# A change to a kernel

A Trainium2 kernel in Tile. Each change is traced through the code before it is run; then its result is given, and at the end why.

## The inputs

From the reference program:

~~~python
kernel_name = 'mk_decoder_postln_d1_seqx_r4_93de76'
~~~

The reference program's inputs, by name, type and shape:

~~~text
x: float32 [8, 256, 512]
ctx_2048: float32 [8, 256, 512]
L0_attn_Wq: float32 [512, 512]
L0_attn_Wk: float32 [512, 512]
L0_attn_Wv: float32 [512, 512]
L0_attn_Wo: float32 [512, 512]
L0_attn_Wdown: float32 [32, 32]
L0_attn_Wup: float32 [32, 32]
L0_xattn_decay: float32 [1, 16, 1]
L0_ffn_gate_cp: float32 [8134]
L0_ffn_up_cp: float32 [8134]
L0_ffn_down_cp: float32 [8134]
~~~

## The kernel

This version passes the check below.

~~~python
from contextlib import ExitStack
import numpy as np
import concourse.bass as bass
import concourse.tile as tile
from concourse import mybir
from concourse.masks import make_identity
from concourse._compat import with_exitstack
F32 = mybir.dt.float32
U32 = mybir.dt.uint32
AF = mybir.ActivationFunctionType
ALU = mybir.AluOpType
AX = mybir.AxisListType
PSUM = bass.MemoryType.PSUM
P = 128
B, T, D = 8, 256, 512
NH, DH = 16, 32
NT = B * T
DC = D // P
INTER = 2048
NCTRL = INTER * D * 10 // 1289
EPS = 1e-5
GT = 512
NG = NT // GT
TC = GT // P
ND = 4
NTILE = INTER // P
NSUM = 8
NSEG = 4
ROT = 244
WIN = 11
STEP, SPAN = 8, 129
RAW = 4 * WIN
K2 = 64
CH = 64
BASE = (
    (0, 0, 0, 0),
    (1, 1, 2, 1),
    (3, 3, 4, 4),
    (5, 5, 6, 6),
    (7, 7, 8, 8),
    (9, 9, 10, 9),
    (12, 11, 12, 11),
    (13, 13, 13, 13),
)
ALONE = (1070, 1135, 1477, 2003, 2025, 2047)
F32_MAX = float(np.finfo(np.float32).max)
def ffn_plan():
    n = INTER * D
    t = np.linspace(0.0, NCTRL - 1.0, n, dtype=np.float64)
    step = (NCTRL - 1.0) / (n - 1.0)
    period = (n - 1.0) / (NCTRL - 1.0)
    piece = np.clip(np.floor(t).astype(np.int64), 0, NCTRL - 2)
    first = (-(float(INTER) * np.arange(D))) % period
    first[first == 0] = period
    order = np.roll(np.argsort(first, kind="stable"), -ROT)
    outs, bounds = [], []
    exact = np.full(INTER, -1)
    for d in range(ND):
        rows = order[d * P : (d + 1) * P]
        lead = first[rows[0]]
        at = first[rows] + np.where(first[rows] < lead - 1e-9, period, 0.0)
        wins = []
        for j in range(-1, 18):
            b = np.clip(np.ceil(at + period * j - 1e-9).astype(int), 0, INTER)
            if b.max() > 0 and b.min() < INTER:
                wins.append((b.min(), b.max()))
                exact[b.min() : b.max()] = d
        outs.append(rows)
        bounds.append(wins)
    copies, perm = [], []
    for d in range(ND):
        todo = sorted(int(h) for h in outs[d])
        runs = []
        for r in range(26):
            m = [h for h in todo if h % 26 == r]
            while m:
                c = 1
                while c < len(m) and m[c] == m[0] + 26 * c:
                    c += 1
                runs.append((m[0], c))
                m = m[c:]
        runs.sort(key=lambda x: (x[1], x[0] // 26, x[0]))
        while runs:
            h0, c = runs.pop(0)
            best = []
            for nxt in [x for x in runs if x[1] == c]:
                dr, chain = nxt[0] - h0, [nxt]
                while (h0 + dr * (len(chain) + 1), c) in runs:
                    chain.append((h0 + dr * (len(chain) + 1), c))
                if len(chain) > len(best):
                    best = chain
            for x in best:
                runs.remove(x)
            dr = best[0][0] - h0 if best else 0
            copies.append((len(perm), h0, len(best) + 1, dr, c))
            for a in range(len(best) + 1):
                perm += [h0 + dr * a + 26 * m for m in range(c)]
        outs[d] = np.array(perm[d * P :])
    kg = piece.reshape(INTER, D)
    knots = [np.flatnonzero(np.diff(kg[i])) + 1 for i in range(INTER)]
    lows = [min(max(STEP * t - 1, 0), SPAN - WIN) for t in range(NTILE)]
    lows = [[a + SPAN * s for s in range(4)] for a in lows]
    may = [[t for t in range(NTILE) if all(any(a <= b <= a + WIN for a in lows[t]) for b in k)] for k in knots]
    segs = []
    for wins in bounds:
        edges = [0] + [x for w in wins for x in w] + [INTER]
        segs.append([(edges[2 * s], edges[2 * s + 1]) for s in range(len(wins) + 1)])
    seg_of = [
        np.array([next(s for s, (a, b) in enumerate(segs[d] + [(0, INTER)]) if a <= i < b) for i in range(INTER)])
        for d in range(ND)
    ]
    def covers(u, d):
        return range(BASE[u][d], BASE[u][d] + NSEG - (u == 0))
    def sums_for(i, d):
        if i in ALONE:
            return [0]
        return [u for u in range(NSUM) if all(e == d or seg_of[e][i] in covers(u, e) for e in range(ND))]
    room = P // ND // NSUM
    held = {(t, d, u): [] for t in range(NTILE) for d in range(ND) for u in range(NSUM)}
    choices = [
        [(t, d, u) for t in may[i] for d in ((exact[i],) if exact[i] >= 0 else range(ND)) for u in sums_for(i, d)]
        for i in range(INTER)
    ]
    def place(i, seen):
        for k in choices[i]:
            if k in seen:
                continue
            seen.add(k)
            if len(held[k]) < room:
                held[k].append(i)
                return True
            for other in list(held[k]):
                if any(k2 not in seen for k2 in choices[other]):
                    held[k].remove(other)
                    if place(other, seen):
                        held[k].append(i)
                        return True
                    held[k].append(other)
        return False
    for i in sorted(range(INTER), key=lambda i: len(choices[i])):
        assert place(i, set())
    def nodes(a, b):
        x = np.arange(a, b, dtype=np.float64)
        if b - a <= 4:
            at = np.concatenate([x, np.full(4 - len(x), float(a))])
            return at, np.eye(max(len(x), 1), 4)[: len(x)]
        at = (a + b - 1) / 2.0 - (b - 1 - a) / 2.0 * np.cos(np.pi * (np.arange(4) + 0.5) / 4)
        f = np.ones((len(x), 4))
        for k in range(4):
            for m in range(4):
                if m != k:
                    f[:, k] *= (x - at[m]) / (at[k] - at[m])
        return at, f
    def taps(sample, k):
        f = sample * step - k
        b = np.stack(
            [
                -0.5 * f + f**2 - 0.5 * f**3,
                1.0 - 2.5 * f**2 + 1.5 * f**3,
                0.5 * f + 2.0 * f**2 - 1.5 * f**3,
                -0.5 * f**2 + 0.5 * f**3,
            ]
        )
        return b, np.stack([np.clip(k + a, 0, NCTRL - 1) for a in (-1, 0, 1, 2)])
    parts = [
        np.array([sorted(held[t, d, u])[m] for d in range(ND) for m in range(room) for u in range(NSUM)])
        for t in range(NTILE)
    ]
    up_b = np.zeros((4, P, INTER // 2))
    up_i = np.zeros((4, P, INTER // 2), np.int64)
    mom = np.zeros((P, DC, 2, 64))
    for t in range(NTILE):
        places = [(np.arange(WIN)[:, None] + np.array(lows[t], dtype=np.float64)).reshape(-1)]
        inside = []
        edges = [0] + [x for a in lows[t] for x in (a, min(a + WIN, D))] + [D]
        for s in range(5):
            a, b = edges[2 * s], edges[2 * s + 1]
            inside.append(min(a, D - 1))
            at = np.full(4, float(inside[-1]))
            if b > a:
                at, f = nodes(a, b)
                for c in (s - 1, s):
                    lo, hi = max(a, c * P), min(b, (c + 1) * P)
                    if 0 <= c < DC and lo < hi:
                        mom[lo - c * P : hi - c * P, c, s - c, t :: NTILE] = f[lo - a : hi - a]
                assert a >= (s - 1) * P and b <= (s + 1) * P
            places.append(at)
        places = np.concatenate(places)
        rows = parts[t][None, :]
        within = np.concatenate([np.minimum(places[:RAW], D - 1).astype(int), np.repeat(inside, 4)])[:, None]
        b, i = taps(rows * D + places[:, None], piece[rows * D + within])
        b = b * (places < D)[None, :, None]
        at = slice(t % 2 * K2, (t % 2 + 1) * K2), slice(t // 2 * P, (t // 2 + 1) * P)
        up_b[:, at[0], at[1]], up_i[:, at[0], at[1]] = b, i
    fact = [[nodes(a, b) if b > a else (np.full(4, float(min(a, INTER - 1))), None) for a, b in s] for s in segs]
    dn_b = np.zeros((4, P, (NTILE + ND) * P))
    dn_i = np.zeros((4, P, (NTILE + ND) * P), np.int64)
    sums = np.zeros((P, NTILE, K2))
    alone = {}
    for t in range(NTILE):
        rows = parts[t]
        for d in range(ND):
            q = slice(d * 32, (d + 1) * 32)
            sample = outs[d][None, :] * INTER + rows[q, None]
            dn_b[:, q, t * P : (t + 1) * P], dn_i[:, q, t * P : (t + 1) * P] = taps(sample, piece[sample])
        for p, i in enumerate(rows):
            u = p % NSUM
            r = t % NSUM + NSUM * (p // NSUM)
            for d in range(ND):
                if d == p // 32:
                    continue
                s = seg_of[d][i]
                if i in ALONE:
                    free = [s for s in range(NSEG) if s not in covers(0, d) or segs[d][s][0] == segs[d][s][1]]
                    taken = alone.setdefault(d, [])
                    taken.append(i)
                    x = free[(len(taken) - 1) // 4] * 4 + (len(taken) - 1) % 4
                    sums[r, t // NSUM * NSUM + u, x * ND + d] = 1.0
                else:
                    x = (s - BASE[u][d]) * 4 + np.arange(4)
                    sums[r, t // NSUM * NSUM + u, x * ND + d] = fact[d][s][1][i - segs[d][s][0]]
    for u in range(NSUM):
        for d in range(ND):
            col = slice((NTILE + d) * P, (NTILE + d + 1) * P)
            for s in range(NSEG):
                a, b = segs[d][BASE[u][d] + s]
                at, inner = fact[d][BASE[u][d] + s][0], np.full(4, min(a, INTER - 1))
                if u == 0 and (s not in covers(0, d) or a == b):
                    at, inner = np.zeros(4), np.zeros(4, np.int64)
                    for k in range(min(4, len(alone[d]))):
                        at[k] = inner[k] = alone[d].pop(0)
                r = ((u % 2 * 16 + s * 4 + np.arange(4)) * 4 + u // 2)[:, None]
                c = np.arange(col.start, col.stop)[None, :]
                inner = piece[outs[d][None, :] * INTER + inner[:, None]]
                dn_b[:, r, c], dn_i[:, r, c] = taps(outs[d][None, :] * INTER + at[:, None], inner)
    assert not any(alone.values())
    return lows, mom, up_b, up_i, dn_b, dn_i, sums, copies, perm
def chunked(*parts):
    return np.ascontiguousarray(np.stack([a.reshape(4, P, -1, CH).transpose(2, 1, 0, 3) for a in parts], 2))
def blocks(a):
    o = np.zeros((P, P), np.float32)
    for j in range(0, P, DH):
        o[j : j + DH, j : j + DH] = a
    return o
class Ordered:
    class Engine:
        def __init__(self, tc, engine):
            self.tc, self.engine = tc, engine
        def __getattr__(self, name):
            f = getattr(self.engine, name)
            return lambda *a, **k: self.tc.keep_in_program_order(f(*a, **k))
    def __init__(self, tc):
        for name in ("tensor", "vector", "scalar", "gpsimd", "sync"):
            setattr(self, name, self.Engine(tc, getattr(tc.nc, name)))
@with_exitstack
def decoder_kernel(ctx: ExitStack, tc: tile.TileContext, x, xT, ctxT, wq, wkT, wvT, woT, wdownT, wup, decay, up_taps, down_taps, mom_f, sum_f, out, plan):
    nc = tc.nc
    scale = 1.0 / float(np.sqrt(DH))
    lows, copies = plan
    const = ctx.enter_context(tc.tile_pool(name="const", bufs=1, side="left"))
    small = ctx.enter_context(tc.tile_pool(name="small", bufs=4, side="left"))
    rows = ctx.enter_context(tc.tile_pool(name="rows", bufs=6, side="left"))
    ps_big = ctx.enter_context(tc.tile_pool(name="ps_big", bufs=4, space=PSUM))
    ps_mm = ctx.enter_context(tc.tile_pool(name="ps_mm", bufs=4, space=PSUM))
    ident = const.tile([P, P], F32, name="ident")
    make_identity(nc, ident)
    neghalf = const.tile([P, 4], F32, name="neghalf")
    nc.gpsimd.memset(neghalf, -0.5)
    x2 = const.tile([P, NT // P, D], F32, name="x2")
    wg = const.tile([P, INTER // 2], F32, name="wg")
    wu = const.tile([P, INTER // 2], F32, name="wu")
    wd = const.tile([P, (NTILE + ND) * P], F32, name="wd")
    done = ExitStack()
    last = done.enter_context(tc.tile_pool(name="last", bufs=1, side="right"))
    mid = ExitStack()
    att = mid.enter_context(tc.tile_pool(name="att", bufs=1, side="right"))
    first = ExitStack()
    early = first.enter_context(tc.tile_pool(name="early", bufs=1, side="right"))
    nc = Ordered(tc)
    units, chains = [], []
    def slot():
        for c in list(chains):
            if next(c, c) is c:
                chains.remove(c)
    def fill(n):
        for i in range(n):
            if units:
                next(units[0][1])
                units[0][2] -= 1
                if not units[0][2]:
                    units.pop(0)
            if i % 2:
                slot()
                some_taps()
    def norm_plain(h, s, o, other=None):
        nm = small.tile([P, 1], F32, tag="nm", name="nm")
        nc.vector.tensor_scalar(nm, s, -1.0 / D, None, ALU.mult)
        yield
        ss = small.tile([P, 1], F32, tag="ss", name="ss")
        nc.scalar.activation(o if other is None else other, h, AF.Square, bias=nm, accum_out=ss)
        yield
        va = small.tile([P, 1], F32, tag="va", name="va")
        nc.gpsimd.tensor_scalar(va, ss, 1.0 / D, EPS, ALU.mult, ALU.add)
        rs = small.tile([P, 1], F32, tag="rs", name="rs")
        nc.gpsimd.tensor_tensor(rs, va, neghalf[:, 0:1], ALU.pow)
        yield
        nc.vector.tensor_scalar(o, h, nm, rs, ALU.add, ALU.mult)
    def norm_wide(h, s, o):
        nm = small.tile([P, 1], F32, tag="nm", name="nm")
        nc.vector.tensor_scalar(nm, s, -1.0 / D, None, ALU.mult)
        mx = small.tile([P, 1], F32, tag="mx", name="mx")
        nc.vector.tensor_reduce(mx, h, AX.X, ALU.max, apply_absolute_value=True)
        yield
        nc.vector.tensor_scalar(mx, mx, 1.0, None, ALU.max)
        c = small.tile([P, 1], F32, tag="c", name="c")
        nc.vector.reciprocal(c, mx)
        nmc = small.tile([P, 1], F32, tag="nmc", name="nmc")
        nc.vector.tensor_tensor(nmc, nm, c, ALU.mult)
        ce = small.tile([P, 1], F32, tag="ce", name="ce")
        nc.vector.tensor_scalar(ce, c, c, EPS, ALU.mult, ALU.mult)
        t = small.tile([P, 1], F32, tag="t", name="t")
        nc.vector.tensor_scalar(t, mx, 2.0**-70, None, ALU.mult)
        yield
        ss = small.tile([P, 1], F32, tag="ss", name="ss")
        nc.scalar.activation(o, h, AF.Square, bias=nmc, scale=c, accum_out=ss)
        yield
        va = small.tile([P, 1], F32, tag="va", name="va")
        nc.vector.tensor_scalar(va, ss, 1.0 / D, ce, ALU.mult, ALU.add)
        rs = small.tile([P, 1], F32, tag="rs", name="rs")
        nc.gpsimd.tensor_tensor(rs, va, neghalf[:, 0:1], ALU.pow)
        tt = small.tile([P, 1], F32, tag="tt", name="tt")
        nc.vector.tensor_scalar(tt, t, t, ss, ALU.mult, ALU.mult)
        ok = small.tile([P, 1], F32, tag="ok", name="ok")
        nc.vector.tensor_scalar(ok, tt, F32_MAX * 2.0**-140, c, ALU.is_le, ALU.mult)
        yield
        rc = small.tile([P, 1], F32, tag="rc", name="rc")
        nc.vector.tensor_tensor(rc, rs, ok, ALU.mult)
        nc.vector.tensor_scalar(o, h, nm, rc, ALU.add, ALU.mult)
    folded, qkvs, rs, sums, xs, yTs = {}, {}, {}, {}, {}, {}
    def taps():
        todo = [(up_taps, s, (wg, wu)) for s in range(INTER // 2 // CH)]
        todo += [(down_taps, s, (wd,)) for s in range(wd.shape[1] // CH)]
        loaded = []
        for at in range(len(todo) + 1):
            if at < len(todo):
                src, s, ws = todo[at]
                c = att.tile([P, 3, 4, CH], F32, tag="taps", name="taps", bufs=2)
                nc.sync.dma_start(out=c[:, : len(ws) + 1], in_=src[s])
                loaded.append(c)
            if at:
                _, s, ws = todo[at - 1]
                c = loaded.pop(0)
                for j, w in enumerate(ws):
                    c4 = c[:, j + 1]
                    nc.gpsimd.tensor_tensor(c4, c4, c[:, 0], ALU.mult)
                    nc.gpsimd.tensor_tensor(c4[:, 0:2, :], c4[:, 0:2, :], c4[:, 2:4, :], ALU.add)
                    nc.gpsimd.tensor_tensor(w[:, s * CH : (s + 1) * CH], c4[:, 0, :], c4[:, 1, :], ALU.add)
            yield
    def some_taps():
        made[0] += 0.62
        while made[0] >= 1:
            made[0] -= 1
            next(weights, None)
    weights, made = taps(), [0]
    def group_tiles(g):
        pool, tag = (att, "odd") if g % 2 else (early, "even")
        return [pool.tile([P, DC, GT], F32, tag=f"{n}_{tag}", name=f"{n}_g") for n in "qkv"]
    def load_x(g):
        xT_g = early.tile([P, DC, GT], F32, tag="xT", name="xT_g")
        nc.sync.dma_start(out=xT_g, in_=xT[:, g * GT : (g + 1) * GT].rearrange("(c p) t -> p c t", p=P))
        return xT_g
    def evict_qkv(g, name, m, ps):
        o = qkvs[g]["qkv".index(name)][:, m, :]
        if name == "q":
            nc.scalar.mul(o, ps, scale)
        elif name == "k":
            nc.vector.tensor_copy(o, ps)
        else:
            nc.scalar.copy(o, ps)
    def project(g, name, m, xT_g):
        ps = ps_mm.tile([P, GT], F32, tag="mm", name=f"ps_{name}")
        for c in range(DC):
            if name == "v":
                lhsT, rhs = xT_g[:, c, m * P : (m + 1) * P], folded[name][:, c, :]
            else:
                lhsT, rhs = folded[name][:, c, m * P : (m + 1) * P], xT_g[:, c, :]
            nc.tensor.matmul(ps, lhsT=lhsT, rhs=rhs, start=(c == 0), stop=(c == DC - 1))
            if c < DC - 1:
                yield
        evict_qkv(g, name, m, ps)
        yield
    def projections(g, xT_g):
        qkvs[g] = group_tiles(g)
        return [[name, project(g, name, m, xT_g), DC] for name in "qkv" for m in range(DC)]
    def recur(n):
        r = last.tile([P, DC, T], F32, tag="r", name="r", bufs=2)
        nc.sync.dma_start(out=r, in_=ctxT[:, n * T : (n + 1) * T].rearrange("(c p) t -> p c t", p=P))
        rs[n] = r
        yield
        yield
        nc.gpsimd.tensor_tensor(r, r, r, ALU.mult)
        yield
        yield
        for ch in range(DC):
            nc.vector.tensor_tensor_scan(
                r[:, ch, :], dec[:, ch : ch + 1].to_broadcast([P, T]), r[:, ch, :], 0.0, ALU.mult, ALU.add
            )
            yield
    def scores(s):
        g, bb, quad = steps[s]
        qT, kT, _ = qkvs[g]
        t0 = bb * T
        sc = [ps_big.tile([P, 2, T], F32, tag="big", name="sc") for _ in range(4)]
        for qc in range(2):
            for j in range(4):
                at = slice(j * DH, (j + 1) * DH)
                nc.tensor.matmul(
                    sc[j][:, qc, :],
                    lhsT=qT[at, quad, t0 + qc * P : t0 + (qc + 1) * P],
                    rhs=kT[at, quad, t0 : t0 + T],
                    start=True,
                    stop=True,
                )
        return sc
    def exponentials(s, j, sc):
        g, bb, quad = steps[s]
        n = g * 2 + bb
        if n not in sums:
            sums[n] = small.tile([P, 2, NH], F32, tag="sums", name="sums")
        h = quad * 4 + j
        nmax = small.tile([P, 2], F32, tag="nmax", name="nmax")
        nc.vector.tensor_reduce(nmax, sc, AX.X, ALU.max, negate=True)
        e = att.tile([P, 2, T], F32, tag="e", name="e", bufs=6)
        for qc in range(2):
            nc.scalar.activation(
                e[:, qc, :], sc[:, qc, :], AF.Exp, bias=nmax[:, qc : qc + 1], accum_out=sums[n][:, qc, h : h + 1]
            )
        return e
    def transposed(e):
        tr = ps_mm.tile([P, 2, T], F32, tag="mm", name="tr_e")
        for kc in range(2):
            for qc in range(2):
                nc.tensor.transpose(tr[:, kc, qc * P : (qc + 1) * P], e[:, qc, kc * P : (kc + 1) * P], ident)
        return tr
    def evicted(tr, copy):
        eT = att.tile([P, 2, T], F32, tag="eT", name="eT", bufs=4)
        copy(eT, tr)
        return eT
    def weighted(s, eTs, av):
        g, bb, quad = steps[s]
        v_g = qkvs[g][2]
        for kc in range(2):
            for j in range(4):
                h = quad * 4 + j
                nc.tensor.matmul(
                    av[j * DH : (j + 1) * DH, quad % 2, :],
                    lhsT=v_g[:, bb * 2 + kc, h * DH : (h + 1) * DH],
                    rhs=eTs[j][:, kc, :],
                    start=(kc == 0),
                    stop=(kc == 1),
                )
    def load_rows(n):
        xs[n] = []
        for qc in range(2):
            x_t = rows.tile([P, D], F32, tag="row", name="x_t")
            r0 = (n * 2 + qc) * P
            nc.sync.dma_start(out=x_t, in_=x[r0 : r0 + P, :])
            xs[n].append(x_t)
    def output(n, qc):
        ps = ps_mm.tile([P, D], F32, tag="mm", name="ps_o")
        for c in range(DC):
            nc.tensor.matmul(
                ps,
                lhsT=yTs[n][c // 2][:, c % 2, qc * P : (qc + 1) * P],
                rhs=w_o[:, c, :],
                start=(c == 0),
                stop=(c == DC - 1),
            )
            if c < DC - 1:
                yield
        h1 = rows.tile([P, D], F32, tag="row", name="h1")
        s1 = small.tile([P, 1], F32, tag="s1", name="s1")
        nc.vector.scalar_tensor_tensor(h1, ps, 1.0, xs[n][qc], ALU.mult, ALU.add, accum_out=s1)
        chains.append(norms(n, qc, h1, s1))
        yield
    def norms(n, qc, h1, s1):
        x1 = rows.tile([P, D], F32, tag="row", name="x1")
        yield from norm_plain(h1, s1, x1)
        tr = ps_mm.tile([P, D], F32, tag="mm", name="tr_r")
        for c in range(DC):
            nc.tensor.transpose(tr[:, c * P : (c + 1) * P], rs[n][:, c, qc * P : (qc + 1) * P], ident)
        yield
        h2 = rows.tile([P, D], F32, tag="row", name="h2")
        s2 = small.tile([P, 1], F32, tag="s2", name="s2")
        nc.vector.scalar_tensor_tensor(h2, tr, 1.0, x1, ALU.add, ALU.mult, accum_out=s2)
        yield from norm_wide(h2, s2, x2[:, n * 2 + qc, :])
    bd_down = early.tile([P, P], F32, name="bd_down")
    bd_up = early.tile([P, P], F32, name="bd_up")
    dec = const.tile([P, DC], F32, name="dec")
    bd_qk = early.tile([P, P], F32, name="bd_qk")
    bd_vo = early.tile([P, P], F32, name="bd_vo")
    w_q = early.tile([P, DC, D], F32, name="w_q")
    w_k = early.tile([P, DC, D], F32, name="w_k")
    w_v = early.tile([P, DC, D], F32, name="w_v")
    w_o = last.tile([P, DC, D], F32, name="w_o")
    folded.update(q=w_q, k=w_k, v=w_v)
    xT_g = early.tile([P, DC, GT], F32, tag="xT", name="xT_g")
    for c in range(DC):
        nc.sync.dma_start(out=w_k[:, c, :], in_=wkT[c * P : (c + 1) * P, :])
        nc.scalar.dma_start(out=xT_g[:, c, :], in_=xT[c * P : (c + 1) * P, 0:GT])
    nc.scalar.dma_start(out=bd_down, in_=wdownT)
    nc.scalar.dma_start(out=bd_up, in_=wup)
    nc.scalar.dma_start(out=dec, in_=decay)
    raw_q = att.tile([P, DC, D], F32, tag="q_odd", name="raw_q")
    nc.sync.dma_start(out=raw_q, in_=wq.rearrange("(c p) i -> p c i", p=P))
    nc.sync.dma_start(out=w_v, in_=wvT.rearrange("(c p) i -> p c i", p=P))
    raw_o = att.tile([P, DC, D], F32, tag="k_odd", name="raw_o")
    nc.sync.dma_start(out=raw_o, in_=woT.rearrange("(c p) i -> p c i", p=P))
    idle = rows.tile([P, D], F32, tag="row", name="idle")
    nc.vector.memset(idle, 1.0)
    ps = ps_mm.tile([P, D], F32, tag="mm", name="ps_idle")
    for n in (D, D, D // 2):
        nc.tensor.matmul(ps[:, :n], lhsT=idle[:, :P], rhs=idle[:, :n], start=True, stop=True)
    NQ = NH // 4
    steps = [(g, bb, quad) for g in range(NG) for bb in range(GT // T) for quad in range(NQ)]
    qkvs[0] = group_tiles(0)
    ks = [ps_big.tile([P, GT], F32, tag="big", name="ps_k0") for _ in range(DC)]
    for c in range(DC):
        for m in range(DC):
            nc.tensor.matmul(
                ks[m], lhsT=w_k[:, c, m * P : (m + 1) * P], rhs=xT_g[:, c, :], start=(c == 0), stop=(c == DC - 1)
            )
    ps = ps_mm.tile([P, 2, P], F32, tag="mm", name="ps_bd")
    nc.tensor.matmul(ps[:, 0, :], lhsT=bd_down, rhs=bd_down, start=True, stop=True)
    nc.tensor.matmul(ps[:, 1, :], lhsT=bd_up, rhs=bd_down, start=True, stop=True)
    nc.vector.tensor_copy(bd_qk, ps[:, 0, :])
    nc.scalar.copy(bd_vo, ps[:, 1, :])
    for m in range(DC):
        evict_qkv(0, "k", m, ks[m])
    for m in range(DC):
        ps = ps_mm.tile([P, D], F32, tag="mm", name="ps_wq")
        for o in range(DC):
            nc.tensor.matmul(
                ps[:, o * P : (o + 1) * P], lhsT=raw_q[:, o, m * P : (m + 1) * P], rhs=bd_qk, start=True, stop=True
            )
        (nc.vector.tensor_copy if m % 2 else nc.scalar.copy)(w_q[:, m, :], ps)
    for name in "qv":
        for m in range(DC):
            for _ in project(0, name, m, xT_g):
                pass
    xT_g = load_x(1)
    chains.append(recur(0))
    sc = scores(0)
    es = [exponentials(0, j, sc[j]) for j in range(4)]
    for m in range(DC):
        ps = ps_mm.tile([P, D], F32, tag="mm", name="ps_wo")
        nc.tensor.matmul(ps, lhsT=bd_vo, rhs=raw_o[:, m, :], start=True, stop=True)
        (nc.vector.tensor_copy if m % 2 else nc.scalar.copy)(w_o[:, m, :], ps)
    slot()
    ffn = {}
    def open_inputs():
        pool = ctx.enter_context(tc.tile_pool(name="inputs", bufs=1, side="left"))
        ffn["pool"] = pool
        ffn["mom"] = mid.enter_context(tc.tile_pool(name="mom", bufs=1, side="right"))
        ffn["dram"] = ctx.enter_context(tc.tile_pool(name="dram", bufs=2, space=bass.MemoryType.DRAM))
        ffn["mf"] = pool.tile([P, DC, 2, K2], F32, name="mf")
        nc.sync.dma_start(out=ffn["mf"], in_=mom_f)
    xgs, reads = {}, []
    def windows(xd, xt, xg):
        past = SPAN * ND - D
        nc.sync.dma_start(out=xd[4 * (SPAN - past) + 3 :: 4, :], in_=xt[:past, 0, :])
        for h, odd, n, j0 in ((0, 0, NTILE // 2 - 1, 1), (1, NTILE - 1, NTILE // 2 - 1, 0)):
            for t, m, j in ((odd, 1, odd // 2), (2 * j0 + h, n, j0)):
                step = 4 * (lows[t + 2][0] - lows[t][0]) if m > 1 else 0
                from_ = bass.AP(xd.tensor, xd.offset + 4 * lows[t][0] * GT, [[GT, RAW], [step * GT, m], [1, GT]])
                nc.sync.dma_start(out=xg[h * K2 : h * K2 + RAW, j : j + m, :], in_=from_)
    def moments(md, xg):
        for h in range(2):
            to = h * K2 + RAW
            from_ = bass.AP(md.tensor, md.offset + h * GT, [[NTILE * GT, 20], [2 * GT, NTILE // 2], [1, GT]])
            nc.sync.dma_start(out=xg[to : to + 20], in_=from_)
    def inputs(b):
        pool, mf = ffn["pool"], ffn["mf"]
        xt = pool.tile([P, DC, GT], F32, tag="x2T", name="x2T")
        xd = ffn["dram"].tile([4 * SPAN, GT], F32, tag="xd", name="xd")
        md = ffn["dram"].tile([1, 20 * NTILE, GT], F32, tag="md", name="md")
        xg = pool.tile([P, NTILE // 2, GT], F32, tag="xg", name="xg", bufs=2)
        xgs[b] = xg
        for c in range(DC):
            tr = ps_mm.tile([P, GT], F32, tag="mm", name="tr_x2")
            for t in range(TC):
                nc.tensor.transpose(tr[:, t * P : (t + 1) * P], x2[:, b * TC + t, c * P : (c + 1) * P], ident)
            (nc.vector.tensor_copy if c % 2 else nc.scalar.copy)(xt[:, c, :], tr)
            nc.gpsimd.dma_start(out=xd[c : 4 * (P - 1 - c) + c + 1 : 4, :], in_=xt[c:, c, :])
            if c:
                row = 4 * (SPAN - c) + c - 1
                nc.sync.dma_start(out=xd[row : row + 4 * c - 3 : 4, :], in_=xt[:c, c, :])
            yield
        if b > 1:
            reads.append(lambda: windows(xd, xt, xg))
        else:
            windows(xd, xt, xg)
        mo = ffn["mom"].tile([P, ND, GT], F32, tag="fin", name="mom")
        ps = {}
        for c in range(DC):
            for s in (c, c + 1):
                if s // 2 not in ps:
                    ps[s // 2] = ps_mm.tile([P, GT], F32, tag="mm", name="ps_mom")
                at = slice(s % 2 * K2, (s % 2 + 1) * K2)
                nc.tensor.matmul(
                    ps[s // 2][at, :],
                    lhsT=mf[:, c, s - c, :],
                    rhs=xt[:, c, :],
                    start=(s == c + 1 or c == 0),
                    stop=(s == c or c == DC - 1),
                )
            if c == 1:
                nc.vector.tensor_copy(mo[:, 0, :], ps[0])
            if c == DC - 1:
                nc.vector.tensor_copy(mo[:, 1, :], ps[1])
                nc.scalar.copy(mo[:K2, 2, :], ps[2][:K2, :])
                nc.gpsimd.dma_start(out=md[:, : 2 * P].rearrange("h (c p) t -> (h p) c t", p=P), in_=mo[:, :2, :])
                nc.gpsimd.dma_start(out=md[0, 2 * P :], in_=mo[:K2, 2, :])
                if b > 1:
                    reads.append(lambda: moments(md, xg))
                else:
                    moments(md, xg)
            yield
    pending = None
    for s, (g, bb, quad) in enumerate(steps):
        n = g * 2 + bb
        if quad == 0 and bb == 0:
            if g + 1 < NG:
                units += projections(g + 1, xT_g)
            else:
                first.close()
                open_inputs()
                units += [["i", inputs(0), 2 * DC], ["i", inputs(1), 2 * DC]]
        if quad == 0 and n:
            load_rows(n - 1)
            o = [["o", output(n - 1, qc), DC] for qc in range(2)]
            if bb and g + 1 < NG:
                units[1:1] = o[:1]
                units.append(o[1])
            else:
                units[1:1] = o
            chains.append(recur(n))
        more = s + 1 < len(steps)
        if more and steps[s + 1][0] != g:
            while any(u[0] != "o" for u in units):
                fill(4)
            if g + 2 < NG:
                xT_g = load_x(g + 2)
        if more:
            sc = scores(s + 1)
        after = []
        def ahead(j):
            if more:
                after.append(exponentials(s + 1, j, sc[j]))
        if quad % 2:
            rec = small.tile([P, 2, 8], F32, tag="rec", name="rec")
            nc.vector.reciprocal(rec, sums[n][:, :, quad // 2 * 8 : quad // 2 * 8 + 8])
            wide = att.tile([P, 2, 8, DH], F32, tag="wide", name="wide")
            nc.vector.tensor_copy(wide, rec.unsqueeze(3).to_broadcast([P, 2, 8, DH]))
        tr0 = transposed(es[0])
        ahead(0)
        eTs = [evicted(tr0, nc.vector.tensor_copy)]
        tr1 = transposed(es[1])
        tr2 = transposed(es[2])
        if pending is not None:
            y, av = pending
            nc.vector.tensor_tensor(y, av, y, ALU.mult)
            pending = None
        eTs.append(evicted(tr1, nc.scalar.copy))
        ahead(1)
        eTs.append(evicted(tr2, nc.vector.tensor_copy))
        fill(2)
        tr3 = transposed(es[3])
        ahead(2)
        eTs.append(evicted(tr3, nc.scalar.copy))
        ahead(3)
        fill(6 if g + 1 < NG else 2)
        if quad % 2:
            tr = ps_mm.tile([P, 2, T], F32, tag="mm", name="tr_rec")
            for q in range(2):
                for qc in range(2):
                    nc.tensor.transpose(
                        tr[:, q, qc * P : (qc + 1) * P],
                        wide[:, qc, q * 4 : q * 4 + 4, :].rearrange("p h r -> p (h r)"),
                        ident,
                    )
            y = last.tile([P, 2, T], F32, tag="yT", name="yT", bufs=4)
            nc.scalar.copy(y, tr)
            yTs.setdefault(n, []).append(y)
        else:
            av = ps_mm.tile([P, 2, T], F32, tag="mm", name="av")
        weighted(s, eTs, av)
        if quad % 2:
            pending = y, av
        es = after
    y, av = pending
    nc.vector.tensor_tensor(y, av, y, ALU.mult)
    nc.scalar.activation(neghalf[:, 3:4], neghalf[:, 2:3], AF.Silu)
    for _ in weights:
        pass
    mid.close()
    load_rows(NG * 2 - 1)
    units += [["o", output(NG * 2 - 1, qc), DC] for qc in range(2)]
    work = ctx.enter_context(tc.tile_pool(name="work", bufs=2, side="left"))
    sf = work.tile([P, NTILE, K2], F32, name="sf", bufs=1)
    nc.sync.dma_start(out=sf, in_=sum_f)
    made[0] = -1e9
    inters, ys, sorted_, xps, nats = {}, {}, {}, {}, {}
    def gate_up(b, j):
        pgs, pus = [], []
        for w, pool, tag, to in ((wg, ps_mm, "mm", pgs), (wu, ps_big, "big", pus)):
            for h in range(2):
                at = slice(h * K2, (h + 1) * K2)
                ps = pool.tile([P, GT], F32, tag=tag, name="pg" if w is wg else "pu")
                nc.tensor.matmul(ps, lhsT=w[at, j * P : (j + 1) * P], rhs=xgs[b][at, j, :], start=True, stop=True)
                to.append(ps)
        for h in range(2):
            sg = work.tile([P, GT], F32, tag="sg", name="sg")
            nc.scalar.activation(sg, pgs[h], AF.Silu)
            inter = work.tile([P, GT], F32, tag="inter", name="inter", bufs=NTILE)
            nc.vector.tensor_tensor(inter, pus[h], sg, ALU.mult)
            inters[b, 2 * j + h] = inter
    def gather(b, t):
        g, r = t // NSUM, t % NSUM
        if not r:
            nats[b, g] = work.tile([P, NSUM, GT], F32, tag=f"nat{g}", name="nat", bufs=1)
        nc.sync.dma_start(out=nats[b, g][r::NSUM], in_=inters[b, t])
    def exact(b, t):
        if t == 0:
            ys[b] = [ps_big.tile([P, GT], F32, tag="big", name=f"y{d}") for d in range(ND)]
        for d in range(ND):
            q = slice(d * 32, (d + 1) * 32)
            nc.tensor.matmul(
                ys[b][d], lhsT=wd[q, t * P : (t + 1) * P], rhs=inters[b, t][q, :], start=(t == 0), stop=False
            )
    def into_sums(b, v):
        if v == 0:
            sorted_[b] = late.tile([P, ND, GT], F32, tag="fin", name="fin")
        acc = ps_mm.tile([P, GT], F32, tag="mm", name="ps_s")
        for g in range(NTILE // NSUM):
            for a in range(2):
                u = 2 * v + a
                nc.tensor.matmul(
                    acc[a * K2 : (a + 1) * K2, :],
                    lhsT=sf[:, g * NSUM + u, :],
                    rhs=nats[b, g][:, u, :],
                    start=(g == 0),
                    stop=(g == NTILE // NSUM - 1),
                )
        o = work.tile([P, GT], F32, tag="inter", name="sum", bufs=NTILE)
        (nc.vector.tensor_copy if v % 2 else nc.scalar.copy)(o, acc)
        nc.gpsimd.dma_start(out=sorted_[b][v::ND], in_=o)
    def finish(b):
        y = late.tile([P, ND, GT], F32, tag="ys", name="ys")
        for d in range(ND):
            nc.tensor.matmul(
                ys[b][d],
                lhsT=wd[:, (NTILE + d) * P : (NTILE + d + 1) * P],
                rhs=sorted_[b][:, d, :],
                start=False,
                stop=True,
            )
            (nc.vector.tensor_copy if d % 2 else nc.scalar.copy)(y[:, d, :], ys[b][d])
        ys[b] = y
    def outcome(b, t):
        tr = ps_mm.tile([P, D], F32, tag="mm", name="tr_y")
        for d in range(ND):
            nc.tensor.transpose(tr[:, d * P : (d + 1) * P], ys[b][:, d, t * P : (t + 1) * P], ident)
        yield
        h3 = rows.tile([P, D], F32, tag="row", name="h3")
        s3 = small.tile([P, 1], F32, tag="s3", name="s3")
        nc.vector.scalar_tensor_tensor(h3, tr, 1.0, xps[b][:, t, :], ALU.mult, ALU.add, accum_out=s3)
        yield from norm_plain(h3, s3, h3, tr)
        r0 = (b * TC + t) * P
        nc.sync.dma_start(out=out[r0 : r0 + P, :], in_=h3)
    def residual(b):
        xp = late.tile([P, TC, D], F32, tag="x2p", name="x2p")
        xps[b] = xp
        i = 0
        for at, h0, n, dr, m in copies:
            for a in range(n):
                nc.gpsimd.tensor_copy(
                    xp[:, :, at + a * m : at + (a + 1) * m],
                    x2[:, b * TC : (b + 1) * TC, h0 + dr * a : h0 + dr * a + 26 * (m - 1) + 1 : 26],
                )
                i += 1
                if i % 6 == 0:
                    yield
    def settle():
        while chains:
            slot()
    for b in range(NG):
        if 0 < b < NG - 1:
            units.append(["i", inputs(b + 1), 2 * DC])
            fill(DC)
        for j in range(NTILE // 2):
            gate_up(b, j)
            gather(b, 2 * j)
            gather(b, 2 * j + 1)
            if b:
                slot()
            if b and j == 2:
                fill(DC)
        if b == 0:
            fill(2 * DC)
        while reads:
            reads.pop(0)()
        for t in range(NTILE):
            exact(b, t)
            if b and t == 0:
                chains += [outcome(b - 1, c) for c in range(TC)]
            slot()
            if b == 0 and t < 5:
                slot()
            if b == 0 and t == 4:
                settle()
                done.close()
                late = ffn["mom"] = ctx.enter_context(tc.tile_pool(name="late", bufs=1, side="right"))
            if t == 7:
                settle()
                chains.append(residual(b))
                for v in range(NSUM // 2):
                    into_sums(b, v)
        assert not units
        finish(b)
    chains += [outcome(NG - 1, t) for t in range(TC)]
    settle()
    mid.close()
def kernel(
    x,
    ctx_2048,
    L0_attn_Wq,
    L0_attn_Wk,
    L0_attn_Wv,
    L0_attn_Wo,
    L0_attn_Wdown,
    L0_attn_Wup,
    L0_xattn_decay,
    L0_ffn_gate_cp,
    L0_ffn_up_cp,
    L0_ffn_down_cp,
):
    import concourse.bacc as bacc
    from concourse.bass_utils import run_bass_kernel_spmd
    x = np.asarray(x).reshape(NT, D)
    lows, mom, up_b, up_i, dn_b, dn_i, sums, copies, perm = ffn_plan()
    pad = np.zeros((4, P, -dn_b.shape[2] % CH))
    dn_b, dn_i = np.concatenate([dn_b, pad], 2), np.concatenate([dn_i, pad.astype(np.int64)], 2)
    ins = {
        "x": x,
        "xT": x.T,
        "ctxT": np.asarray(ctx_2048).reshape(NT, D).T,
        "wq": L0_attn_Wq,
        "wkT": np.asarray(L0_attn_Wk).T,
        "wvT": np.asarray(L0_attn_Wv).T,
        "woT": np.asarray(L0_attn_Wo).T,
        "wdownT": blocks(np.asarray(L0_attn_Wdown).T),
        "wup": blocks(L0_attn_Wup),
        "decay": np.repeat(np.asarray(L0_xattn_decay).reshape(NH), DH).reshape(DC, P).T,
        "up_taps": chunked(up_b.astype(np.float32), np.asarray(L0_ffn_gate_cp)[up_i], np.asarray(L0_ffn_up_cp)[up_i]),
        "down_taps": chunked(dn_b.astype(np.float32), np.asarray(L0_ffn_down_cp)[dn_i]),
        "mom_f": mom.astype(np.float32),
        "sum_f": sums.astype(np.float32),
    }
    nc = bacc.Bacc("TRN2", target_bir_lowering=False, num_devices=1)
    arrays, args = {}, []
    for name, a in ins.items():
        a = np.ascontiguousarray(a)
        arrays[f"in_{name}"] = a
        args.append(nc.dram_tensor(f"in_{name}", a.shape, mybir.dt.from_np(a.dtype), kind="ExternalInput").ap())
    args.append(nc.dram_tensor("out_0", (NT, D), F32, kind="ExternalOutput").ap())
    with tile.TileContext(nc) as tc:
        decoder_kernel(tc, *args, (lows, copies))
    r = run_bass_kernel_spmd(nc, [arrays], core_ids=[0])
    return r.results[0]["out_0"][:, np.argsort(perm)].reshape(B, T, D)
~~~

## The check

Each version is built for the chip and then run in the instruction-level simulator with its race detector on. The run must end, and the outputs must be finite and agree with the reference within bounds. A version can fail by a data race, a semaphore race, a deadlock, NaN or inf, wrong values, a read of memory that it has not written, or a refusal by the build. The simulator fills memory that was never written with NaN and refuses most reads of bytes that still belong to an earlier tile. Tile gives a tile its slot at its first write; tiles of one tag take their slots in the order in which the code first writes them, while other ready work may be reordered; a deadlock over slots is found when the kernel is built.

## Change 1, to the kernel above

~~~diff
--- before.py
+++ after.py
@@ -260,8 +260,9 @@
     const = ctx.enter_context(tc.tile_pool(name="const", bufs=1, side="left"))
     small = ctx.enter_context(tc.tile_pool(name="small", bufs=4, side="left"))
     rows = ctx.enter_context(tc.tile_pool(name="rows", bufs=6, side="left"))
-    ps_big = ctx.enter_context(tc.tile_pool(name="ps_big", bufs=4, space=PSUM))
     ps_mm = ctx.enter_context(tc.tile_pool(name="ps_mm", bufs=4, space=PSUM))
+    scored = ExitStack()
+    ps_big = scored.enter_context(tc.tile_pool(name="ps_big", bufs=4, space=PSUM))
     ident = const.tile([P, P], F32, name="ident")
     make_identity(nc, ident)
     neghalf = const.tile([P, 4], F32, name="neghalf")
@@ -706,17 +707,21 @@
     mid.close()
     load_rows(NG * 2 - 1)
     units += [["o", output(NG * 2 - 1, qc), DC] for qc in range(2)]
+    scored.close()
+    ps_big = ctx.enter_context(tc.tile_pool(name="ps_four", bufs=1, space=PSUM))
     work = ctx.enter_context(tc.tile_pool(name="work", bufs=2, side="left"))
     sf = work.tile([P, NTILE, K2], F32, name="sf", bufs=1)
     nc.sync.dma_start(out=sf, in_=sum_f)
     made[0] = -1e9
-    inters, ys, sorted_, xps, nats = {}, {}, {}, {}, {}
+    inters, ys, sorted_, xps, nats, late_chains, ups = {}, {}, {}, {}, {}, [], {}
     def gate_up(b, j):
         pgs, pus = [], []
-        for w, pool, tag, to in ((wg, ps_mm, "mm", pgs), (wu, ps_big, "big", pus)):
+        if not j:
+            ups[b] = ps_big.tile([P, 4, GT], F32, tag="big4", name="pu")
+        for w, to in ((wg, pgs), (wu, pus)):
             for h in range(2):
                 at = slice(h * K2, (h + 1) * K2)
-                ps = pool.tile([P, GT], F32, tag=tag, name="pg" if w is wg else "pu")
+                ps = ps_mm.tile([P, GT], F32, tag="mm", name="pg") if w is wg else ups[b][:, j % 2 * 2 + h, :]
                 nc.tensor.matmul(ps, lhsT=w[at, j * P : (j + 1) * P], rhs=xgs[b][at, j, :], start=True, stop=True)
                 to.append(ps)
         for h in range(2):
@@ -732,12 +737,17 @@
         nc.sync.dma_start(out=nats[b, g][r::NSUM], in_=inters[b, t])
     def exact(b, t):
         if t == 0:
-            ys[b] = [ps_big.tile([P, GT], F32, tag="big", name=f"y{d}") for d in range(ND)]
-        for d in range(ND):
-            q = slice(d * 32, (d + 1) * 32)
-            nc.tensor.matmul(
-                ys[b][d], lhsT=wd[q, t * P : (t + 1) * P], rhs=inters[b, t][q, :], start=(t == 0), stop=False
-            )
+            ys[b] = ps_big.tile([P, ND, TC, P], F32, tag="big4", name="y")
+        for c in range(TC):
+            for d in range(ND):
+                q = slice(d * 32, (d + 1) * 32)
+                nc.tensor.matmul(
+                    ys[b][:, d, c, :],
+                    lhsT=inters[b, t][q, c * P : (c + 1) * P],
+                    rhs=wd[q, t * P : (t + 1) * P],
+                    start=(t == 0 and c == 0),
+                    stop=(t == NTILE - 1 and c == TC - 1),
+                )
     def into_sums(b, v):
         if v == 0:
             sorted_[b] = late.tile([P, ND, GT], F32, tag="fin", name="fin")
@@ -756,27 +766,31 @@
         (nc.vector.tensor_copy if v % 2 else nc.scalar.copy)(o, acc)
         nc.gpsimd.dma_start(out=sorted_[b][v::ND], in_=o)
     def finish(b):
-        y = late.tile([P, ND, GT], F32, tag="ys", name="ys")
+        new = [outcome(b, c) for c in range(TC)]
+        for _ in range(2):
+            for chain in new:
+                next(chain)
+        late_chains.extend(new)
+    def outcome(b, c):
+        h3 = rows.tile([P, D], F32, tag="row", name="h3")
+        h, x2p = (a.rearrange("p (d o) -> p d o", d=ND) for a in (h3, xps[b][:, c, :]))
+        nc.vector.scalar_tensor_tensor(h, ys[b][:, :, c, :], 1.0, x2p, ALU.mult, ALU.add)
+        yield
+        acc = ps_mm.tile([P, D], F32, tag="mm", name="ps_c")
         for d in range(ND):
             nc.tensor.matmul(
-                ys[b][d],
-                lhsT=wd[:, (NTILE + d) * P : (NTILE + d + 1) * P],
-                rhs=sorted_[b][:, d, :],
-                start=False,
+                acc[:, d * P : (d + 1) * P],
+                lhsT=sorted_[b][:, d, c * P : (c + 1) * P],
+                rhs=wd[:, (NTILE + d) * P : (NTILE + d + 1) * P],
+                start=True,
                 stop=True,
             )
-            (nc.vector.tensor_copy if d % 2 else nc.scalar.copy)(y[:, d, :], ys[b][d])
-        ys[b] = y
-    def outcome(b, t):
-        tr = ps_mm.tile([P, D], F32, tag="mm", name="tr_y")
-        for d in range(ND):
-            nc.tensor.transpose(tr[:, d * P : (d + 1) * P], ys[b][:, d, t * P : (t + 1) * P], ident)
-        yield
-        h3 = rows.tile([P, D], F32, tag="row", name="h3")
         s3 = small.tile([P, 1], F32, tag="s3", name="s3")
-        nc.vector.scalar_tensor_tensor(h3, tr, 1.0, xps[b][:, t, :], ALU.mult, ALU.add, accum_out=s3)
-        yield from norm_plain(h3, s3, h3, tr)
-        r0 = (b * TC + t) * P
+        nc.vector.scalar_tensor_tensor(h3, acc, 1.0, h3, ALU.mult, ALU.add, accum_out=s3)
+        yield
+        o = work.tile([P, D], F32, tag="o", name="o", bufs=2)
+        yield from norm_plain(h3, s3, h3, o)
+        r0 = (b * TC + c) * P
         nc.sync.dma_start(out=out[r0 : r0 + P, :], in_=h3)
     def residual(b):
         xp = late.tile([P, TC, D], F32, tag="x2p", name="x2p")
@@ -803,6 +817,8 @@
             gather(b, 2 * j)
             gather(b, 2 * j + 1)
             if b:
+                if late_chains:
+                    chains.append(late_chains.pop(0))
                 slot()
             if b and j == 2:
                 fill(DC)
@@ -812,8 +828,6 @@
             reads.pop(0)()
         for t in range(NTILE):
             exact(b, t)
-            if b and t == 0:
-                chains += [outcome(b - 1, c) for c in range(TC)]
             slot()
             if b == 0 and t < 5:
                 slot()
@@ -827,8 +841,9 @@
                 for v in range(NSUM // 2):
                     into_sums(b, v)
         assert not units
+        settle()
         finish(b)
-    chains += [outcome(NG - 1, t) for t in range(TC)]
+    chains += late_chains
     settle()
     mid.close()
 def kernel(
~~~

### Trace

1. The hunks, in order.
- Hunk 1: `ps_big` moves after `ps_mm` and into its own stack `scored`, so it can be closed early. Still 4 + 4 banks.
- Hunk 2: `scored.close()`, then the new PSUM pool `ps_four` (bufs=1) under the name `ps_big`. `gate_up` writes the up products into `ups[b]`, `[P, 4, GT]` fp32, tag `big4`, at slice `j % 2 * 2 + h`.
- Hunk 3: `exact` writes `ys[b]`, `[P, ND, TC, P]`, tag `big4`, with operands swapped and new start/stop flags.
- Hunk 4: `finish` only starts four `outcome` chains. `outcome` reads `ys[b][:, :, c, :]` on VectorE, runs four matmuls into `acc` (tag `mm`), and uses the new `work` tile `o` (bufs=2). The SBUF tile `ys` in `late` and the transposes go.
- Hunk 5: one late chain joins `chains` per `j`.
- Hunks 6 and 7: the old start of the chains goes, `settle()` comes before `finish(b)`, and the tail adds `late_chains`.

2. Does PSUM fit? `ps_mm` holds 4 banks. `big4` is 4 × 512 × 4 = 8192 bytes per partition, 4 banks, for both shapes. After `scored.close()` the total is 8 banks. `ps_big` was opened last among the PSUM pools, so it closes in stack order. Its last tiles are the `sc` of step 31, made while s = 30; `scores` is not called after the loop. `gate_up` and `exact` look up `ps_big` when called, so they see `ps_four`. It fits exactly.

3. Does the single `big4` slot deadlock? The write order is `ups[0]`, `ys[0]`, `ups[1]`, `ys[1]`, and so on. The last reader of `ups[b]` is `tensor_tensor(inter, pus[h], sg, ...)` at j = 7, which is traced before `exact(b, 0)`. The readers of `ys[b]` are the four first `scalar_tensor_tensor` calls, traced in the first `next` round of `finish(b)`, before `gate_up(b + 1, 0)`. They need four `row` slots and `xps[b]`. After `settle()` every earlier `row` tile has all its accessors traced, so 4 of the 6 slots come free. No cycle forms.

4. Banks of `ups[b]`. j = 0 writes banks 0 and 1, j = 1 banks 2 and 3, j = 2 banks 0 and 1 again, j = 7 banks 2 and 3. The halves h = 0 and h = 1 take operands from partitions 0–63 and 64–127, which are different row tiles. The Trainium skill, in "PSUM — Partial Sum Buffer", says different row tiles must not write one bank at the same time. Here h picks the bank, so bank parity equals row tile. The rewrite at j + 2 follows the VectorE read at j through the tile's write-after-read dependency. Each matmul has `start=True, stop=True` over 512 columns, one bank.

5. Banks of `ys[b]`. Index d steps 512 fp32, so bank d holds `ys[b][:, d]`, and c picks columns c·128 to c·128 + 127. Both operands start at partition 32d with K = 32; M = 128 and N = 128. Row tile d only ever writes bank d. The handover between `ups` and `ys` passes through VectorE reads and the slot release. The full-height matmul that the old `finish` put on these banks now goes to `acc` in `ps_mm`, so no second tiling mode writes them.

6. Do the flags accumulate correctly? The same skill page states that a first matmul clears the written-bits of the whole bank on the quadrants it writes, and that a later matmul without the flag overwrites where the bit is clear and adds where it is set. It also names this idiom: the flag only on the first matmul in the bank, with disjoint columns.
- t = 0, c = 0: `start=True` for each d clears bank d on all four quadrants (M = 128) and writes columns 0–127.
- t = 0, c = 1 to 3: the bits are clear, so the old `ups` data is overwritten.
- t = 7 and t = 15: all bits are set, so every matmul adds.
- `stop` falls on t = 15, c = 3, the last write to each bank.

Nothing else writes these banks in between, since `into_sums` uses `ps_mm`. The page warns that a second first matmul would clear an open group; there is one per bank per b. The reads in `finish` come after the stop.

7. Are the values the same? The old code formed `y_d[o, tok] = Σ_q wd[q, o] · inter[q, tok]` and transposed it to `[tok, d·128 + o]`. The new code forms `inter[q, c-block].T @ wd[q]`, which is `[tok, o]` directly. The view `p (d o) -> p d o` puts it at column d·128 + o of `h3` and of `xps[b][:, c, :]`. The sums part is `sorted_[b][:, d, c-block].T @ wd[:, (NTILE + d) block]`, also `[tok, o]`, written to `acc[:, d·128:]`. The four `start=True` matmuls share one bank, nothing accumulates there, and a start clears only bits. `h3 = acc + h3` with `accum_out=s3` sums the full row. Output row `r0` uses c as it used t.

8. Are the operands legal? Each `scalar_tensor_tensor` has one PSUM input. The first reads a `[P, 4, 128]` pattern whose middle step is one bank inside the tile's row of 2048 elements; "Advanced Engine Details and Errata" in the Trainium skill says trn2 can read several banks in one instruction. All operands start at partition 0. `o` is only the scratch target of the Square activation in `norm_plain` and has no reader.

9. Who writes `xps[b]` before the earlier read? `residual(b)` joins `chains` at t = 7 and gets 8 `slot()` calls through t = 15. The new `settle()` would trace any rest of its copies before `finish(b)`. This closes the moved read.

10. Tag `fin` in `late` has one slot, shared by `sorted_[b]` and `mo`. All readers of `sorted_[b]` are now in the second `next` round of `finish(b)`. The next `fin` write is `mo` in `inputs(b + 2)`, reached by `fill(DC)` at j = 2 of the next b, which is later. The four `acc` tiles take up to four `mm` slots, and each is read in the same step that writes it.

11. Small tags, bufs=4. `s3` has four live tiles in four slots, each read by `nm` when its chain resumes. In block b + 1, chain 0 joins at j = 0, chain 1 at j = 1, and so on to j = 3. With the extra `slot()` calls of `fill(DC)` at j = 2 for b = 1 and 2, all four finish by j = 6, since each needs four more `next` calls. At most four `nm` are live. Tag `o` with 2 slots: the third Square waits only for the first Square on the same ScalarE queue. The tail for b = 3 runs four chains in lockstep, four of each small tag.

12. SBUF. The left side gains 2 × 2048 bytes for `o`, and `late` loses 8192 bytes. The net is smaller once `late` is open. Before that, `work` coexists with `last`: `w_o` 8192, `r` 2 × 4096, `yT` 4 × 2048, so 24576 bytes. The left side holds const about 51.7 KB (`x2` 32768, `wg` and `wu` 8192, `wd` 10240, `ident` 512), rows 12288, inputs 43008 and work about 77824 (`sf` 4096, `sg` 4096, `inter` 32768, two `nat` 32768, `o` 4096). Together that is about 209.5 KB plus `small`, whose roughly 20 tags × 4 slots at 32 bytes or a little more add about 3 KB. The bytes: 51744 + 12288 + 43008 + 77824 + 24576 = 209440. The small tags nm, ss, va, rs, mx, c, nmc, ce, t, tt, ok, rc, s1, s2, s3, nmax at 128 each give 2048, `sums` 512 and `rec` 256, so 2816. The total is 212256 against about 212,800, leaving about 540 bytes.

13. Forecast. No fault is certain. The narrowest point is SBUF, which fits by about 540 bytes on this count. The riskiest new access is the shared-bank accumulation in `exact`, closed by `start=(t == 0 and c == 0)` with one bank per d. The version should pass.

Verdict before the run: it passes the check (chance of passing: 66 in 100).

### Result

The version passed the check. It also gave the right result on a Trainium2 chip.

## Why change 1 passed

A near version failed with a data race:

~~~text
PsumBankConflict: PSUM bank conflict (core 0): PE WRITE(y1_4284) and the earlier PE WRITE(y1_4284) both use PSUM bank 3, partitions 0-31, and nothing orders them: the earlier instruction is PE instruction #1507 and engine PE is only synchronized with PE instructions through #1489. PSUM collision: two Tensor Engine matmuls from different row tiles (stationary operands at SBUF partitions 32 and 0, tiling mode 32x128) write the same PSUM bank quadrant (partitions 0-127 and 0-127) without ordering. The PE array runs different row tiles of one tiling mode concurrently; on trn2 this is NRT error 1004 (PSUM_COLLISION) at 4 or more fp32 columns per matmul and silently wrong sums at 1-2 columns.
[cut]
~~~

From that version to this one (the hunks that bear on the fault; 6 others are left out):

~~~diff
--- before.py
+++ after.py
@@ -733,15 +738,14 @@
     def exact(b, t):
         if t == 0:
-            ys[b] = [ps_big.tile([P, D], F32, tag="big", name=f"y{c}") for c in range(TC)]
-        for i in range(TC):
+            ys[b] = ps_big.tile([P, ND, TC, P], F32, tag="big4", name="y")
+        for c in range(TC):
             for d in range(ND):
-                c = (i + d) % TC
                 q = slice(d * 32, (d + 1) * 32)
                 nc.tensor.matmul(
-                    ys[b][c][:, d * P : (d + 1) * P],
+                    ys[b][:, d, c, :],
                     lhsT=inters[b, t][q, c * P : (c + 1) * P],
                     rhs=wd[q, t * P : (t + 1) * P],
-                    start=(t == 0 and i == 0),
-                    stop=False,
+                    start=(t == 0 and c == 0),
+                    stop=(t == NTILE - 1 and c == TC - 1),
                 )
     def into_sums(b, v):
~~~

The likeliest break was the group of row-tiled matmuls in `exact`: `q = slice(d * 32, (d + 1) * 32)` puts the four `d` on four row tiles. The Trainium skill, in "PSUM — Partial Sum Buffer", states that different row tiles must not write one bank at once and that software has to keep them apart. The message states the same rule.

The near version gave each token block a bank, `ys[b][c][:, d * P : (d + 1) * P]`, so all four row tiles wrote every bank. The rotation `c = (i + d) % TC` only spaced them in issue order. For `y1`, i = 0, d = 1 (partition 32) is followed three matmuls later by i = 1, d = 0 (partition 0). That fits "SBUF partitions 32 and 0" and is likely the pair reported.

This version allocates `[P, ND, TC, P]` and writes `ys[b][:, d, c, :]`. Index `d` steps 4 × 128 fp32 = 2048 bytes, one bank, so row tile d writes bank d alone. The kernel before the change had the same protection through one tile per `d`. `start=(t == 0 and c == 0)` leaves one first matmul per bank, with disjoint columns for each `c`, an idiom the same skill page gives. The run on the chip gave the right result.

The trace in hindsight. Step 5 decided it: "Row tile d only ever writes bank d"; step 6 closed the accumulation. Step 5's "no second tiling mode writes them" holds only within one `ys[b]`: `gate_up` writes the same four banks from 64-row tiles, and the VectorE reads order the two.

Step 10: `inputs(b + 2)` exists only for b = 0 and 1; after b = 2 the next `fin` write is `sorted_[3]` in `into_sums`, which is also later.

Step 11: "for b = 1 and 2" is false; `if b and j == 2: fill(DC)` also calls `slot()` for b = 3. The chains still finish by j = 6.

Step 12: const "51744" leaves 32 bytes for the two small tiles `neghalf` and `dec` together. At 32 bytes each const is 51776, the total 212288 and the margin 32 bytes smaller. The 32-byte padding and the limit of about 212,800 were estimates; the build settles that SBUF fits and that the single `big4` slot does not deadlock.

To carry over. When a change re-lays the PSUM outputs of matmuls whose operands start at partitions 0, 32, 64 and 96, map each row tile to its bank and check that no bank quadrant is written by two row tiles of one tiling mode without a wait or an explicit drain. Rotating the issue order does not order them.
